# A change to a kernel

A Trainium2 kernel in raw Bass. Each change is traced through the code before it is run; then its result is given, and at the end why.

## The kernel

This version passes the check below. Parts that the changes do not touch are left out, as marked.

~~~python
from contextlib import ExitStack
import concourse.bass as bass
from concourse import mybir
P = 128
CH = 512
NT = CH // P
EPS = 1e-5
ALU = mybir.AluOpType
ACT = mybir.ActivationFunctionType
AX = mybir.AxisListType
F32 = mybir.dt.float32
I32 = mybir.dt.int32
# ... lines 13 to 19 stand in the diff
            eng.wait_ge(sem, per * c + k)
    else:
        eng.wait_ge(sem, c * per + k)
def wait_apart(eng, passed, waits):
    for sem, per, c, k in waits:
        wait(eng, sem, per, c, k)
        if not isinstance(c, int):
            eng.sem_inc(passed, 1)
def mamba_moe_kernel(nc, x, ln_g, ln_b, W_in, conv_w, conv_b, W_xproj, W_dt, b_dt, A_log, D_param, W_out,
                     Wg, bg, W1, b1, W2, b2, gamma, beta, out):
    B, L, D = x.shape
    DI = W_in.shape[1] // 2
    G = DI // P
    KD = D // P
    N = A_log.shape[1]
    R = W_dt.shape[0]
    TAPS = conv_w.shape[2]
    HALO = TAPS - 1
    NC = B * L // CH
    assert L == 2 * CH and NC % 2 == 0 and NT == 4 and G == 4 and KD == 2 and R + 2 * N == 96
    E = Wg.shape[1]
    T = NC * NT
    xf = x.rearrange("b l d -> (b l) d")
    x_t = xf.rearrange("(c i p) d -> c p i d", p=P, i=NT)
    x1_dram = nc.dram_tensor("x1_scratch", (B * L, D), F32, kind="Internal").ap()
    x1_t = x1_dram.rearrange("(c i p) d -> c p i d", p=P, i=NT)
    b_dram = nc.dram_tensor("b_scratch", (2, 2 * N, CH), F32, kind="Internal").ap()
    xs_dram = nc.dram_tensor("xs_scratch", (E * xs_region(T) + (E - 1) * P, D + 2), F32, kind="Internal").ap()
    F = W1.shape[2]
    KF = F // P
    with ExitStack() as ctx:
        NTT = 2 * T + E - 1
        ident = ctx.enter_context(nc.sbuf_tensor("ident", [P, P], F32))
        turned_h = ctx.enter_context(nc.sbuf_tensor("turned_h", [P, KD * CH], F32))
        tabi = ctx.enter_context(nc.sbuf_tensor("tile_table", [P, 2, NTT], I32))
        landed = turned_h[:, 0:NTT + 1]
        changed = turned_h[:, NTT + 1:2 * NTT + 1]
        aside = turned_h[:, 2 * NTT + 1:2 * NTT + 1 + RING]
        order = turned_h[:, 3 * NTT + 1:4 * NTT + 1].bitcast(I32)
# ... lines 59 to 66 left out
        assert E * KF * D == N * CH
        w2 = rows_c[:]
        experts = []
        for h in range(2):
            half = slice(h * E // 2, (h + 1) * E // 2)
            experts.append((w2.rearrange("p (e k d) -> p e k d", e=E, k=KF)[:, half],
                            W2[half].rearrange("e (k p) d -> p e k d", p=P)))
        w1_all = ctx.enter_context(nc.sbuf_tensor("w1_all", [P, KD * 2 * DI + (N - 4) * CH], F32))
        win_flat = w1_all[:, 0:KD * 2 * DI]
        b_rows = w1_all[:, KD * 2 * DI:]
        delta = ctx.enter_context(nc.sbuf_tensor("delta", [P, G * CH], F32))
        drive_u = ctx.enter_context(nc.sbuf_tensor("drive_u", [P, 2 * CH], F32))
        assert E * D == G * CH and E * KD * F == KD * 2 * DI + (N - 4) * CH and 2 * KD * F == KD * 2 * DI
        w1_t = W1.rearrange("e (p k) f -> p e (k f)", k=KD)
# ... lines 81 to 91 left out
        mamba_block(nc, x_t, x1_t, b_dram, ln_g, ln_b, W_in, conv_w, conv_b, W_xproj, W_dt, b_dt, A_log, D_param,
                    W_out, Wg, bg, xs_dram, ident, turned_h, tabi, landed, changed, aside, tab_e, tab_r, aside_done, scat, order, order_done, acc_dram, rows_c, experts, w_in,
                    win_flat, b_rows, delta, drive_u, expert_rows, w1_parts, w1_in, NC, D, DI, G, KD, N, R, TAPS, HALO)
        moe_block(nc, x1_dram, out.rearrange("b l d -> (b l) d").rearrange("(c i p) d -> c p i d", p=P, i=NT),
                  xs_dram, ident, tabi, aside, tab_e, tab_r, aside_done, scat, order, order_done, acc_dram,
                  w1_all, w1_in, w2, w_in, b1r, b1_in, b2b, gm, bt, small_in, NC, D, KD, E, F)
def early_tiles(nt, experts):
    return CUTS[0] * 2 * nt - experts + 1
def xs_region(tiles):
    return (tiles + 1) * P
def mamba_block(nc, x_t, x1_t, b_dram, ln_g, ln_b, W_in, conv_w, conv_b, W_xproj, W_dt, b_dt, A_log, D_param,
                W_out, Wg, bg, xs_dram, ident, turned_h, tabi, landed, changed, aside, tab_e, tab_r, aside_done, scat, order, order_done, acc_dram, rows_c, experts, w_ready,
                win_flat, b_rows, delta, drive_u, expert_rows, w1_parts, w1_in, NC, D, DI, G, KD, N, R,
# ... lines 105 to 116 left out
    T = NC * NT
    REG = xs_region(T)
    XW = D + 2
    NTT = 2 * T + E - 1
    NE = early_tiles(NT, E)
    NK = len(CUTS) + 1
    NSEG = NK * E
    PADS = E + NTT - 2 * T
# ... lines 125 to 130 left out
    with ExitStack() as ctx:
        def sb(name, shape, dt=F32):
            return ctx.enter_context(nc.sbuf_tensor(name, shape, dt))
        def sem(name):
            return ctx.enter_context(nc.semaphore(name))
        win = win_flat.rearrange("p (k n) -> p k n", k=KD)
# ... lines 137 to 143 left out
        lng = sb("lng", [P, KD])
        lnb = sb("lnb", [P, KD])
# ... lines 146 to 150 left out
        mv = sb("mv", [P, NT, 2])
        eps = sb("eps", [P, 2])
        nm = sb("nm", [P, 2, NT])
# ... lines 154 to 156 left out
        nb = sb("nb", [P, 3, 2, NT])
        sc = sb("sc", [P, 3, NT])
        hT = turned_h[:].rearrange("p (k n) -> p k n", k=KD)
# ... lines 160 to 191 left out
        wg = sb("wg", [P, KD, E])
# ... lines 193 to 198 left out
        rT = xb[:].rearrange("p i d -> p (i d)").rearrange("p (k n) -> p k n", k=KD)
# ... lines 200 to 205 left out
        seen = sb("seen", [P, E])
# ... lines 207 to 259 left out
        meta = sem("row_meta_done")
# ... lines 261 to 312 left out
        EARLY_AT = [CUTS[0] * SG + at for at in (47, 48, 50, 51)] + [(CUTS[0] + 1) * SG + at for at in range(46, 54)] + [
            c * SG + 47 for c in CUTS[1:]]
# ... lines 315 to 321 left out
        def due(at, offset, d, span=SG):
            c, rest = divmod(at - offset, span)
# ... lines 324 to 326 left out
        def there(kind, g, d, c, only):
            if only is not None:
                return c == only
            return (kind, g, d) not in [u[:3] for at, special in ((0, START), (NC - 1, END)) if c == at
                                        for u in special]
        table = [(kind, g, 0, -1, 1, 0) for kind, g in FIRST]
        for c in range(NC + 2):
            table += [(kind, g, c + d, c * SG + at, parts, lag) for kind, g, d, at, parts, lag, only in uses
                      if 0 <= c + d < NC and there(kind, g, d, c, only)]
        for u, v in zip(table[len(FIRST):], table[len(FIRST) + 1:]):
            assert u[3] + u[4] <= v[3] + v[4], (u, v)
# ... lines 338 to 388 left out
        def early_table(q):
            return proj("rank", 0, q)[0:1, 64:64 + 2 * P].rearrange("p (k t) -> p k t", k=2)[:, :, 0:NE]
# ... lines 391 to 394 left out
        def _(sync):
# ... lines 396 to 420 left out
            def load_b(q, m):
# ... lines 422 to 425 left out
                row = 2 * brow(m)
                sync.dma_start(bb[:, row:row + 2, :], b_dram[q % 2, 2 * m:2 * m + 2, :].partition_broadcast(P)
# ... lines 428 to 449 left out
            ):
                with nc.allow_non_contiguous_dma(reason="small weights"):
# ... lines 452 to 495 left out
            for j in range(E, PADS):
                r = E * REG + (j - E) * P
                sync.dma_start(xs_dram[r:r + P, :], pad).then_inc(pad_out, 16)
# ... lines 499 to 503 left out
            for e in range(E // 2):
                end_row = sync.value_load(padi[0:1, e:e + 1], min_val=0, max_val=E * REG - P)
                sync.dma_start(xs_dram[bass.ds(end_row, P), :], pad).then_inc(pad_out, 16)
# ... lines 507 to 510 left out
        def _(dve):
# ... lines 512 to 520 left out
            def stats_b(q):
# ... lines 522 to 524 left out
                for i in range(NT):
                    ins = dve.bn_aggr(mv[:, i, :], st[:, i, :])
                ins.then_inc(ln_step, 1)
            def route_step(q, j):
# ... lines 529 to 539 left out
                elif j in (2, 8):
                    ins = dve.tensor_tensor_scan(cn[:].rearrange(flat), first[:].rearrange(flat),
                                                 equals(q).rearrange(flat), 0.0, ALU.mult, ALU.add)
                elif j in (3, 9):
                    ins = dve.scalar_tensor_tensor(sel[:, j // 9], cn[:], 1.0, equals(q), ALU.is_equal, ALU.mult)
                elif j == 4:
                    ins = dve.scalar_tensor_tensor(lg[:], sel[:, 0], -3e38, logits(q), ALU.mult, ALU.add)
# ... lines 547 to 550 left out
                elif j == 7:
                    dve.wait_ge(meta, 2 * q)
                    ins = dve.tensor_tensor(ex[:], second(q), mx[:], ALU.subtract)
                elif j == 10:
                    dve.wait_ge(proj_full, full("rank", 0, q))
                    ins = dve.tensor_tensor(pick[:], sel[:], ranks(q).unsqueeze(1).broadcast_to([P, 2, NT, E]),
                                            ALU.mult)
                elif j == 11:
                    dve.wait_ge(scat, 16 * 2 * NT * q)
                    with nc.allow_low_precision(reason="one term of the sum is not zero, a row number"):
                        ins = dve.tensor_reduce(sli[:], pick[:], AX.X, ALU.add)
                else:
                    if q == CUTS[0]:
                        dve.wait_ge(tab_e, 4)
                        dve.tensor_tensor_scan(first_end[:, 1:], ones[:, 0:E], full_tiles(q), 0.0, ALU.mult, ALU.add
                                               ).then_inc(tab_e, 1)
                    if q == CUTS[0] + 1:
                        dve.tensor_copy(tabi[0:1, :, 0:NE], early_table(q)).then_inc(tab_e, 1)
# ... lines 569 to 572 left out
            def early_step(j):
                if j == 0:
                    dve.wait_ge(*routed(CUTS[0] - 1, 13))
# ... lines 576 to 583 left out
                elif j == 4:
                    dve.wait_ge(tab_e, 5)
                    ins = dve.tensor_scalar(first_end[:, 1:], first_end[:, 1:], float(NE), None, ALU.min)
# ... lines 587 to 591 left out
                elif j == 7:
                    dve.wait_ge(tab_e, 7)
                    ins = dve.tensor_scalar(first_jump[:], had[:, 0], float(-P), float(REG), ALU.mult, ALU.add)
# ... lines 595 to 597 left out
                elif j == 9:
                    dve.wait_ge(tab_e, 9)
                    ins = dve.tensor_tensor(first_jump[:], first_passed[:], first_jump[:], ALU.mult)
# ... lines 601 to 606 left out
                else:
                    dve.wait_ge(*routed(CUTS[j - 11] - 1, 13))
                    ins = count_tiles(j - 10, base)
                ins.then_inc(tab_e, 1)
            def first_conv(g):
                dve.wait_ge(*emptied("x", g, 0))
                dst = xslot(0, g)
                dve.tensor_scalar(dst, xin[:, g, 0:CH], cw[:, g, 0:1], cb[:, g:g + 1], ALU.mult, ALU.add
                                  ).then_inc(conv_step, 1)
                for k in range(1, TAPS):
                    dve.wait_ge(conv_step, TAPS * g + k)
                    dve.scalar_tensor_tensor(dst, xin[:, g, k:k + CH], cw[:, g, k:k + 1], dst, ALU.mult, ALU.add
# ... lines 619 to 623 left out
            def scan(c, g, n):
# ... lines 625 to 647 left out
                dve.tensor_tensor_scan(dst, decay, drive, init, ALU.mult, ALU.add).then_inc(scan_done, 1)
            def weigh(t, j):
# ... lines 650 to 657 left out
                dve.tensor_tensor(wd[:, s % NWD], states(k, 2), cc[:, n:n + 2, :], ALU.mult
                                  ).then_inc(wd_done, 1)
            def gate(t):
# ... lines 661 to 665 left out
                dve.tensor_tensor(z, ps_y[:], z, ALU.mult).then_inc(gated, 1)
            def last_stats():
# ... lines 668 to 673 left out
                for i in range(NT):
                    dve.wait_ge(last_step, i + 1)
                    dve.bn_aggr(mv[:, i, :], st[:, i, :]).then_inc(last_step, 1)
            def last_rows():
# ... lines 678 to 683 left out
                for i in range(2, NT):
                    ins = dve.tensor_scalar(stage[:, i, 0:D], hx[:, i, :], x_ln[:, 0, i:i + 1], x_ln[:, 1, i:i + 1],
                                            ALU.mult, ALU.add)
# ... lines 687 to 700 left out
            for g in range(G):
                for k in range(TAPS):
                    dve.tensor_scalar(taps[:, g, k, :], ident[:], cw[:, g, k:k + 1], None, ALU.mult)
                ins = dve.tensor_scalar(skipd[:, g, :], ident[:], dp[:, g:g + 1], None, ALU.mult)
# ... lines 705 to 711 left out
            for i in range(NT):
                ins = dve.tensor_scalar(hx[:, i, :], xb[:, i, :], rr[:, 1, 0, i:i + 1], nb[:, 1, 0, i:i + 1],
                                        ALU.mult, ALU.add)
            ins.then_inc(norm_done, 1)
            dve.wait_ge(a_exp, 1)
            dve.tensor_scalar(a_neg[:], a_neg[:], -1.0, None, ALU.mult).then_inc(const_done, 1)
            for g in range(2):
                add_dt(0, g)
            for at in range(STEPS):
# ... lines 721 to 735 left out
                for offset, g in ADD_DT:
                    q = due(at, offset, 1)
                    if q is not None:
                        add_dt(q, g)
                for j, offset in enumerate(STATS):
                    q = due(at, offset, 2)
                    if q is not None:
                        (stats_a, stats_b)[j](q)
                for j, offset in enumerate(ROUTE):
                    q = due(at, offset, -1)
# ... lines 746 to 749 left out
            count = [0]
            def link(ins):
                count[0] += 1
                ins.then_inc(tab_r, 1)
                dve.wait_ge(tab_r, count[0])
# ... lines 755 to 764 left out
            dve.tensor_tensor(changed[0:1, 0:NE - 1], tabi[0:1, 1, 1:NE], tabi[0:1, 1, 0:NE - 1], ALU.not_equal
                              ).then_inc(order_done, 1)
            dve.wait_ge(order_done, 1)
            dve.scalar_tensor_tensor(order[0:1, 0:NE - 1], changed[0:1, 0:NE - 1], 16.0, landed[0:1, 0:NE - 1], ALU.mult,
# ... lines 769 to 774 left out
            link(dve.tensor_tensor_scan(ends[:, 1:], ones[:, 0:NSEG], size, 0.0, ALU.mult, ALU.add))
            link(dve.tensor_tensor(ahead, earlier, ends[:, 0:NSEG], ALU.subtract))
            link(dve.scalar_tensor_tensor(begins[:, 0:NSEG].rearrange("p (k e) -> p k e", e=E),
                                          ahead.rearrange("p (k e) -> p k e", e=E), float(P),
                                          base[:].unsqueeze(1).broadcast_to([P, NK, E]), ALU.mult, ALU.add))
            link(dve.tensor_scalar(begins[:, NSEG:], ends[:, NSEG:], float(-P), float(E * REG), ALU.mult, ALU.add))
            link(dve.tensor_tensor(jump, begins[:, 1:], begins[:, 0:NSEG], ALU.subtract))
            link(dve.tensor_scalar(passed_by, ends[:, 1:], idf[:, 0, 0:1], None, ALU.is_le))
            link(dve.tensor_tensor(jump, passed_by, jump, ALU.mult))
# ... lines 784 to 786 left out
            link(dve.tensor_tensor(next_e, passed_by, next_e, ALU.mult))
            link(dve.tensor_reduce(tile_at[:, 1:2], next_e, AX.X, ALU.add))
            dve.wait_ge(rows_turned, 1)
            link(dve.tensor_copy(tabi[0:1, :, NE:], ps_y[0:1, 2:4, 0:NTT - NE]))
            dve.tensor_tensor(changed[0:1, NE:NTT - 1], tabi[0:1, 1, NE + 1:], tabi[0:1, 1, NE:NTT - 1], ALU.not_equal
                              ).then_inc(order_done, 1)
            dve.wait_ge(order_done, 3)
            dve.scalar_tensor_tensor(order[0:1, NE:NTT - 1], changed[0:1, NE:NTT - 1], 16.0, landed[0:1, NE:NTT - 1],
                                     ALU.mult, ALU.add).then_inc(order_done, 1)
        @block.gpsimd
        def _(pool):
# ... lines 798 to 807 left out
            def factors(q):
                pool.wait_ge(rs_done, 3 * q + 2)
                pool.tensor_tensor(nb[:, q % 3], rr[:, q % 3], nm[:, 0, :].unsqueeze(1).broadcast_to([P, 2, NT]),
                                   ALU.mult).then_inc(prm, 1)
            def factors_x1(q):
                pool.wait_ge(rsr_done, 2 * q + 2)
                pool.tensor_tensor(x_ln[:, 1, :], x_ln[:, 0, :], nm[:, 1, :], ALU.mult).then_inc(prm1, 1)
            def scatter(q, k, i):
                if i == 0:
                    pool.wait_ge(*routed(q, 11))
                    pool.wait_ge(meta, 2 * q + k + 1)
                if (q, k, i) == (NC - 1, 0, 0):
                    pool.wait_ge(xn_dve, 1)
                pool.indirect_dma_start(
                    out=xs_dram, out_offset=bass.IndirectOffsetOnAxis(ap=sli[:, k, i:i + 1], axis=0),
                    in_=rows_from(q, k)[:, i, :], in_offset=None).then_inc(scat, 16)
            def times_u(t):
# ... lines 825 to 831 left out
                pool.tensor_tensor(du[:, g % 2, :], dl[:, g, :], xslot(q, g), ALU.mult).then_inc(du_done, 1)
            def times_b(t, m):
                c, g = t // G, t % G
                k = t * HB + m
                row = 2 * brow(m)
# ... lines 837 to 842 left out
                pool.tensor_tensor(dbu[:, k % NBU], du[:, g % 2, :].unsqueeze(1).broadcast_to([P, 2, CH]),
                                   bb[:, row:row + 2, :], ALU.mult).then_inc(dbu_done, 1)
            def weigh(t, j):
                c, g = t // G, t % G
                n = STAGED[j]
                rows = slice(n, n + 4, 3)
                s = 3 * t + j
                pool.wait_ge(scan_done, t * N + n + 4)
                if c % 2 == 0:
                    pool.tensor_copy(carry[:, g, rows], ss[:, s % 2, :, CH - 1]).then_inc(carry_pool, 1)
# ... lines 853 to 857 left out
                pool.tensor_tensor(wp[:, s % 2], ss[:, s % 2], cc[:, rows, :], ALU.mult
# ... lines 859 to 862 left out
            for at in range(STEPS // 2):
# ... lines 864 to 870 left out
                if at == NC * G * HB + 3:
                    pool.iota(landed, pattern=[[16, (NTT + 3) // 4], [0, 4]], base=0, channel_multiplier=0,
                              allow_small_or_imprecise_dtypes=True).then_inc(counts_made, 1)
                    pool.iota(aside, pattern=[[P, RING]], base=T * P, channel_multiplier=1,
# ... lines 875 to 883 left out
                for offset, k, i in SCATTER:
                    q = due(at, offset, -1, G * HB)
# ... lines 886 to 888 left out
        def _(act):
            def set_halo(q):
# ... lines 891 to 896 left out
                else:
                    act.copy(xin[:, :, 0:HALO], xin[:, :, CH:CH + HALO]).then_inc(halo, 1)
            def inv_std(q, step):
                r = q % 3
                if step == 0:
# ... lines 902 to 904 left out
                    act.mul(nm[:, 0, :], mv[:, :, 0], -1.0)
                    act.activation(pw[:, 0, :], mv[:, :, 1], ACT.Ln, bias=eps[:, 0:1], scale=1.0 + EPS)
                    act.activation(pw[:, 1, :], mv[:, :, 1], ACT.Ln, bias=eps[:, 1:2]).then_inc(rs_done, 1)
# ... lines 908 to 915 left out
            def stats_x1(q, step):
                if q == NC - 1:
                    return
                if step == 0:
# ... lines 920 to 923 left out
                    act.mul(nm[:, 1, :], sums[:], -1.0 / D).then_inc(lnr_step, 1)
                else:
# ... lines 926 to 933 left out
                    for i in range(NT):
                        ins = act.activation(junk[:, i, 0:D], hx[:, i, :], ACT.Square, bias=nm[:, 1, i:i + 1],
                                             accum_out=sqs[:, i:i + 1])
                    ins.then_inc(lnr_step, 1)
            def inv_std_x1(q, step):
# ... lines 939 to 941 left out
                elif step == 0:
                    act.wait_ge(last_step, 2 * NT)
                    act.wait_ge(prm1, q)
                    act.mul(nm[:, 1, :], mv[:, :, 0], -1.0)
                    act.activation(pw1[:], mv[:, :, 1], ACT.Ln, bias=eps[:, 1:2]).then_inc(rsr_done, 1)
# ... lines 947 to 951 left out
            def normalise(q, tiles):
# ... lines 953 to 959 left out
                for i in tiles:
                    ins = act.activation(hx[:, i, :], xb[:, i, :], ACT.Identity, bias=nb[:, r, 0, i:i + 1],
# ... lines 962 to 975 left out
            def row_meta(q, k):
# ... lines 977 to 980 left out
                rows = rows_from(q, k)
                if k == 0:
                    act.copy(stage[:, :, D], wt[:])
                else:
                    for i in range(NT):
                        act.mul(rows[:, i, D:D + 1], ex[:, i:i + 1], wt[:, i:i + 1])
                act.copy(rows[:, :, D + 1], idf[:, 0, q * NT:(q + 1) * NT]).then_inc(meta, 1)
            def weight_exp(q, step):
# ... lines 989 to 994 left out
                else:
                    act.wait_ge(e_done, 3 * q + 2)
                    if q > 0:
                        act.wait_ge(meta, 2 * q)
                    act.activation(wt[:], den[:], ACT.Exp, scale=-1.0).then_inc(e_done, 1)
            def residual_base(q):
# ... lines 1001 to 1003 left out
                for i in range(NT):
                    ins = act.activation(hx[:, i, :], hx[:, i, :], ACT.Identity, bias=nb[:, r, 1, i:i + 1],
                                         scale=sc[:, r, i:i + 1])
                ins.then_inc(xl_done, 1)
            def empty(kind, g, q):
# ... lines 1009 to 1013 left out
                elif kind == "x":
                    if g == 0:
                        act.wait_ge(halo, q + 1)
                    act.copy(xin[:, g, HALO:], src).then_inc(taken, 1)
                elif kind == "z":
                    if g == 0 and q >= 2:
                        act.wait_ge(proj_full, full("out", 1, q - 2))
                    act.copy(zt[:, q % 2, g, :], src).then_inc(taken, 1)
# ... lines 1022 to 1027 left out
                elif kind == "dbc":
# ... lines 1029 to 1031 left out
                    act.copy(dbc[0:R + 2 * N, :], src[0:R + 2 * N, :]).then_inc(taken, 1)
                elif kind == "turnx":
# ... lines 1034 to 1037 left out
                    act.copy(rT[:, g, :], src).then_inc(taken, 1)
# ... lines 1039 to 1042 left out
                elif kind == "turnu":
                    act.wait_ge(tb_done, 2 * NTP * (q * G + g))
                    act.copy(duT[:].rearrange("p i d -> p (i d)"), src).then_inc(taken, 1)
                elif kind == "bturn":
                    act.wait_ge(dg_done, NTP * q)
                    rows = src[:, 0:NT * 2 * N].rearrange("p (i n) -> p i n", i=NT)
                    for p, b in enumerate(BMS):
                        ins = act.copy(bT[:, :, p, :], rows[:, :, 2 * b:2 * b + 2])
                    ins.then_inc(taken, 1)
                elif kind == "out" and q == NC - 1:
                    act.copy(hx[:, 2 * g:2 * g + 2, :], src.rearrange("p (i d) -> p i d", i=2)).then_inc(taken, 1)
# ... lines 1054 to 1058 left out
                else:
                    act.copy(zt[:, q % 2, :, g * P:(g + 1) * P], src.rearrange("p (i d) -> p i d", i=NT)
# ... lines 1061 to 1110 left out
            def keep(k):
                t, n = k // N, k % N
                act.wait_ge(*released(k))
                act.copy(carry[:, t % G, n:n + 2], states(k, 2)[:, :, CH - 1]).then_inc(carry_act, 1)
# ... lines 1115 to 1128 left out
            for dst, src in ((lng[:], ln_g.rearrange("(k p) -> p k", p=P)), (lnb[:], ln_b.rearrange("(k p) -> p k", p=P))):
                with nc.allow_non_contiguous_dma(reason="small weights"):
                    act.dma_start(dst, src).then_inc(w_first, 16)
            for dst, src in ((cw[:], conv_w.rearrange("(g p) o k -> p g (o k)", p=P)),
                             (dp[:], D_param.rearrange("(g p) -> p g", p=P)),
                             (cb[:], conv_b.rearrange("(g p) -> p g", p=P))):
                with nc.allow_non_contiguous_dma(reason="small weights"):
# ... lines 1136 to 1176 left out
            for at in range(STEPS):
# ... lines 1178 to 1202 left out
                for j, offset in enumerate(INV_STD):
                    q = due(at, offset, 2)
                    if q is not None:
                        inv_std(q, j)
                for j, offset in enumerate(STATS_X1):
                    q = due(at, offset, -1)
                    if q is not None:
                        stats_x1(q, j)
                for j, offset in enumerate(INV_STD_X1):
                    q = due(at, offset, -1)
# ... lines 1213 to 1218 left out
                for j, offset in enumerate(EXP_W):
                    q = due(at, offset, -1)
                    if q is not None:
                        weight_exp(q, j)
                for j, offset in enumerate(START_DIAGONALS):
                    if at == offset:
                        diagonals(0, 2 + j)
                for j, offset in enumerate(DIAGONALS):
                    q = due(at, offset, 1)
                    if q:
                        diagonals(q, j)
                for k, offset in enumerate((IDS_0, IDS_1 if at < NC * SG else IDS_0)):
                    q = due(at, offset, -1)
# ... lines 1232 to 1239 left out
            for e in range(E // 2, E):
                end_row = act.value_load(padi[0:1, e:e + 1], min_val=0, max_val=E * REG - P)
                act.dma_start(xs_dram[bass.ds(end_row, P), :], pad).then_inc(pad_out, 16)
        @block.tensor
        def _(pe):
# ... lines 1245 to 1247 left out
            def project(kind, g, q, part, parts):
# ... lines 1249 to 1259 left out
                elif kind == "x":
# ... lines 1261 to 1263 left out
                    for k in range(KD * part // parts, KD * (part + 1) // parts):
                        ins = pe.matmul(dst, win[:, k, g * P:(g + 1) * P], hT[:, k, :],
                                        start=(k == 0), stop=(k == KD - 1))
                elif kind == "z":
                    for k in range(KD * part // parts, KD * (part + 1) // parts):
                        ins = pe.matmul(dst, hT[:, k, g * P:(g + 1) * P], win[:, k, DI:2 * DI],
                                        start=(k == 0), stop=(k == KD - 1))
# ... lines 1271 to 1294 left out
                elif kind == "logit":
                    for k in range(KD):
# ... lines 1297 to 1299 left out
                    for i in range(NT):
                        for k in range(KD):
                            ins = pe.matmul(dst[:, i * E:(i + 1) * E], rT[:, k, i * P:(i + 1) * P], wg[:, k, :],
                                            start=False, stop=(k == KD - 1), skip_group_check=True)
                elif kind == "rank":
# ... lines 1305 to 1309 left out
                    if q == CUTS[0]:
                        pe.wait_ge(tab_e, 4)
                        pe.matmul(dst[:, 64:64 + E], ones[:], over[:, 0], start=False, stop=False, skip_group_check=True)
                    if q == CUTS[0] + 1:
# ... lines 1314 to 1431 left out
            for at in range(STEPS):
# ... lines 1433 to 1439 left out
                for kind, g, d, offset, parts, _, only in uses:
                    for part in range(parts):
                        q = due(at, offset + part, d)
                        if q is not None and there(kind, g, d, q - d, only):
                            project(kind, g, q, part, parts)
            pe.wait_ge(tab_r, 1)
            pe.wait_ge(gated, NC * G)
            pe.matmul(ps_y[:, 1, 0:NSEG], ones[:], over[:, 1:].rearrange("p k e -> p (k e)"), start=True, stop=True
                      ).then_inc(counts_summed, 1)
            pe.wait_ge(tab_r, 14)
            for k in range(2):
                ins = pe.matmul(ps_y[0:1, 2 + k, :], tile_at[:, k:k + 1], ident[:], start=(k == 0), stop=(k == 1),
                                skip_group_check=True)
            ins.then_inc(rows_turned, 1)
def rows_of(t, c):
    return t[c] if isinstance(c, int) else t[bass.ds(c, 1)].rearrange("c p i d -> (c p) i d")
def wait_slot(eng, sem, t, ring, slot, per=16, more=0):
    if isinstance(t, int):
        v = per * (t // ring + 1 + more)
        if v > 0:
            eng.wait_ge(sem, v)
    else:
        wait(eng, sem, per // ring, t, per * (1 + more) - per // ring * slot)
def moe_block(nc, x1_dram, out_t, xs_dram, ident, tabi, aside, tab_e, tab_r, aside_done, scat, order, order_done, acc_dram,
              w1, w1_in, w2, w_in, b1r, b1_in, b2b, gm, bt, small_in, NC, D, KD, E, F):
    KF = F // P
    T = NC * NT
    NTT = 2 * T + E - 1
    NE = early_tiles(NT, E)
# ... lines 1469 to 1475 stand in the diff
    W = CT * D
    PIECES = T // CT
    SLOTS = 4
    LOADS = 8
# ... lines 1480 to 1488 stand in the diff
        def sem(name):
            return ctx.enter_context(nc.semaphore(name))
        b1t = sb("b1_turned", [P, E * KF])
        eps = sb("r_eps", [P, 1])
        x1 = sb("r_x1", [P, T * D])
        ee = sb("ee", [P, LOADS, W])
        yn = sb("yn", [P, 4, W])
# ... lines 1496 to 1505 stand in the diff
        w1s = sb("w1_tile", [P, 2, KD, F])
        hT = sb("e_hT", [P, 2, KF, P])
        ot = sb("ot", [P, 2, D])
        ow = sb("ow", [P, RING, D])
        ps_h = ctx.enter_context(nc.psum_tensor("e_ps_h", [P, 2, 2, CH], F32))
        ps_o = ctx.enter_context(nc.psum_tensor("e_ps_o", [P, 2, CH], F32))
        ps_b = ctx.enter_context(nc.psum_tensor("e_ps_b", [P, 2, CH], F32))
        passed = sem("e_passed")
        b1_done = sem("b1_turned")
        b1_copied = sem("b1_copied")
        t_in = [sem(f"tile_loaded{i}") for i in range(RING)]
        x_turned = sem("x_turned")
        meta_copied = sem("meta_copied")
        w1_set = sem("w1_tile_set")
        h_full = sem("h_full")
        h_done = sem("h_done")
        h_act = sem("h_done_on_scalar")
        o_full = sem("o_full")
        o_done = sem("o_done")
        o_weighed = sem("o_weighed")
        idx_done = sem("idx_done")
        t_out = [sem(f"tile_stored{i}") for i in range(RING)]
        x1_in = sem("c_x1_loaded")
        x1_up = sem("x1_slices_ready")
# ... lines 1530 to 1536 stand in the diff
        done = sem("c_done")
        o_out = sem("out_stored")
        block = ctx.enter_context(nc.Block())
        def tiles(eng, body, extra, rest):
            for s in range(PEEL):
                body(s, s % RING)
            with eng.Fori(0, TURNS) as i:
                for r in range(PEEL, PEEL + RING):
                    body(i * RING + r, r % RING)
                extra(i)
            eng.wait_ge(tab_r, 15)
            for s in range(NE, NTT + LAG):
# ... lines 1549 to 1555 stand in the diff
        def pieces_at(s):
            return [c for c in range(LAST_PIECE) if PIECE_AT[c] == s] if isinstance(s, int) else []
        def real(t):
            return not isinstance(t, int) or 0 <= t < NTT
        def inner(par, j):
            return ps_h[:, par, j // 2, j % 2 * P:j % 2 * P + P]
        def there(c):
            return 0 <= c < PIECES
        def piece(c):
            return x1[:, c * W:(c + 1) * W]
        def rows_of(t, c):
            n = NT // CT
            return t[c // n][:, c % n * CT:c % n * CT + CT, :]
        def batch(c):
            return next(j for j, (first, count) in enumerate(BATCHES) if first <= c < first + count)
        def ends_batch(c):
            return there(c) and sum(BATCHES[batch(c)]) == c + 1
        def part(i):
            return x1[:, bass.ds(i * W, W)].rearrange("p (j d) -> p j d", d=D)
        @block.sync
        def _(sync):
            def load_tile(t, slot):
                if real(t):
                    off = sync.value_load(tabi[0:1, 0, bass.ds(t, 1)], min_val=0, max_val=xs_dram.shape[0] - P)
                    if isinstance(t, int) and t == 0:
                        sync.wait_ge(scat, 16 * 2 * T)
# ... lines 1582 to 1591 stand in the diff
                if there(c):
                    k = next(k for k in range(len(CUTS) + 1) if k == len(CUTS) or c < CUTS[k] * NT // CT)
                    if c == (CUTS[k - 1] * NT // CT if k else 0):
                        for slot in range(RING):
                            sync.wait_ge(t_out[slot], 16 * len(range(slot, BEFORE[k], RING)))
                    b = c % LOADS
                    if c >= LOADS:
                        sync.wait_ge(scaled, c - LOADS + 1)
                    sync.dma_start(ee[:, b].rearrange("p (i d) -> p i d", i=CT), rows_of(acc_t, c)).then_inc(c_in[b], 16)
            sync.wait_ge(tab_e, 14)
            tiles(sync, load_tile, nothing, load_piece)
        @block.vector
        def _(dve):
            dve.memset(eps[:], EPS).then_inc(x1_up, 1)
            dve.wait_ge(aside_done, 1)
            dve.wait_ge(b1_done, 1)
            dve.tensor_copy(b1t[:], ps_b[:, 0, 0:E * KF]).then_inc(b1_copied, 1)
            dve.wait_ge(b1_copied, 1)
            dve.wait_ge(small_in, 16 * 3)
# ... lines 1611 to 1619 stand in the diff
                    t = s - 1
                    e = dve.value_load(tabi[0:1, 1, bass.ds(t, 1)], min_val=0, max_val=E - 1)
                    wait(dve, h_full, 1, t, 1)
                    wait(dve, o_full, 1, t, -1)
                    for j in range(KF // 2):
                        ins = dve.tensor_scalar(hT[:, 1 - par, j, :], inner(1 - par, j),
                                                b1t[:, bass.ds(e * KF + j, 1)], 0.0, ALU.add, ALU.max)
                    ins.then_inc(h_done, 1)
                if real(s - 2):
                    t, old = s - 2, (slot + 2) % RING
                    e = dve.value_load(tabi[0:1, 1, bass.ds(t, 1)], min_val=0, max_val=E - 1)
                    wait(dve, o_full, 1, t, 1)
                    wait(dve, o_weighed, 1, t, -1)
                    dve.tensor_tensor(ot[:, par, :], ps_o[:, par, 0:D], b2b[:, bass.ds(e * D, D)], ALU.add
                                      ).then_inc(o_done, 1)
                    wait_slot(dve, t_out[old], t, RING, old, more=-1)
                    wait(dve, meta_copied, 1, t, 1)
                    dve.tensor_tensor(idx[:, old, :], meta[:, old, 1:], aside[:, old:old + 1], ALU.min
                                      ).then_inc(idx_done, 1)
                    wait(dve, o_done, 1, t, 1)
                    dve.tensor_scalar(ow[:, old, :], ot[:, par, :], meta[:, old, 0:1], None, ALU.mult
                                      ).then_inc(o_weighed, 1)
            def add_beta(i):
                dve.wait_ge(x1_in, i * 16 + 16)
                dve.tensor_tensor(part(i), part(i), bt.unsqueeze(1).broadcast_to([P, CT, D]), ALU.add
                                  ).then_inc(x1_up, 1)
            def gather(c):
                b = c % SLOTS
                dve.wait_ge(c_in[c % LOADS], 16 * (c // LOADS + 1))
                if c > 0:
                    dve.wait_ge(c_stat, 2 * c)
                for i in range(CT):
                    ins = dve.bn_stats(st[:, i, :], ee[:, c % LOADS, i * D:i * D + D])
# ... lines 1653 to 1662 stand in the diff
                    dve.wait_ge(done, c - 3)
                dve.tensor_tensor(yn[:, c % 4].rearrange("p (i d) -> p i d", d=D),
# ... lines 1665 to 1670 stand in the diff
                    scale(c - 3)
            tiles(dve, tile_step, add_beta, piece_step)
# ... lines 1673 to 1678 stand in the diff
                    t, old = s - 2, (slot + 2) % RING
                    wait_apart(pool, passed, [(o_weighed, 1, t, 1), (idx_done, 1, t, 1)])
                    if real(t - 2):
                        earlier = (old + 2) % RING
                        wait_slot(pool, t_out[earlier], t - 2, RING, earlier)
                        if not isinstance(t, int):
                            pool.sem_inc(passed, 1)
                    last = (old + 3) % RING
                    if isinstance(t, int) and (0 < t <= RING or t == NE):
                        wait_slot(pool, t_out[last], t - 1, RING, last)
                    elif real(t - 1):
                        rows = pool.value_load(order[0:1, bass.ds(t - 1, 1)], min_val=16, max_val=16 * NTT)
                        pool.wait_ge(t_out[last], rows)
                        pool.sem_inc(passed, 1)
# ... lines 1693 to 1713 stand in the diff
            tiles(pool, store_tile, nothing, piece_step)
        @block.scalar
        def _(act):
            act.preload_act_table_set("natural_log_exp_and_others")
            act.wait_ge(tab_e, 14)
            act.wait_ge(w1_in, 16 * (E - 1))
            act.wait_ge(b1_copied, 1)
            def tile_step(s, slot):
                par = slot % 2
                if real(s):
                    e = act.value_load(tabi[0:1, 1, bass.ds(s, 1)], min_val=0, max_val=E - 1)
# ... lines 1725 to 1733 stand in the diff
                    wait(act, h_full, 1, t, 1)
                    wait(act, o_full, 1, t, -1)
                    for j in range(KF // 2, KF):
                        ins = act.activation(hT[:, 1 - par, j, :], inner(1 - par, j), ACT.Relu,
                                             bias=b1t[:, bass.ds(e * KF + j, 1)])
                    ins.then_inc(h_act, 1)
                for c in pieces_at(s):
                    piece_step(c)
            def load_x1(i):
                act.wait_ge(x1_up, i + 1)
                act.dma_start(part(i), x1_dram[bass.ds(i * (CT * P), CT * P), :]
                              .rearrange("(j p) d -> p j d", p=P)).then_inc(x1_in, 16)
            def factors(j):
                c, count = BATCHES[j]
                slots = slice(c % SLOTS, c % SLOTS + count)
# ... lines 1749 to 1755 stand in the diff
            def normalise(c):
                b = c % SLOTS
                act.wait_ge(c_nb, batch(c) + 1)
                act.wait_ge(c_rs, 2 * batch(c) + 2)
                for i in range(CT):
                    ins = act.activation(ee[:, c % LOADS, i * D:i * D + D], ee[:, c % LOADS, i * D:i * D + D], ACT.Identity,
                                         bias=nb[:, b, i:i + 1], scale=rs[:, b, i:i + 1])
                ins.then_inc(normed, 1)
            def store(c):
                act.wait_ge(done, c + 1)
                act.dma_start(rows_of(out_t, c), piece(c).rearrange("p (i d) -> p i d", i=CT)).then_inc(o_out, 16)
            def piece_step(c):
                if there(c - 2):
# ... lines 1769 to 1776 stand in the diff
        def _(pe):
            pe.wait_ge(b1_in, 16)
            pe.transpose(ps_b[:, 0, 0:E * KF], b1r, ident[0:E * KF, 0:E * KF]).then_inc(b1_done, 1)
            def spin(times):
                for _ in range(times):
                    pe.matmul(ps_b[:, 1, 0:P], ident[:], ident[:], start=True, stop=True)
            pe.wait_ge(tab_e, 14)
            pe.wait_ge(w_in, 16 * 2)
            spin(14)
            def tile_step(s, slot):
                par = slot % 2
                if real(s - 1):
                    t = s - 1
                    wait(pe, x_turned, 1, t, 1)
                    wait(pe, w1_set, 1, t, 1)
                    wait(pe, h_done, 1, t, -1)
                    wait(pe, h_act, 1, t, -1)
                    for j in range(KF):
                        for k in range(KD):
                            ins = pe.matmul(inner(1 - par, j), w1s[:, 1 - par, k, j * P:(j + 1) * P],
                                            xT[:, 1 - par, :, k, :], start=(k == 0), stop=(k == KD - 1))
                    ins.then_inc(h_full, 1)
                if real(s - 2):
                    t = s - 2
                    e = pe.value_load(tabi[0:1, 1, bass.ds(t, 1)], min_val=0, max_val=E - 1)
                    wait(pe, h_done, 1, t, 1)
                    wait(pe, h_act, 1, t, 1)
                    wait(pe, o_done, 1, t, -1)
                    for k in range(KF):
                        ins = pe.matmul(ps_o[:, par, 0:D], hT[:, par, k, :],
                                        w2[:, bass.ds((e * KF + k) * D, D)], start=(k == 0), stop=(k == KF - 1))
# ... lines 1808 to 1832 left out
~~~

## The check

Each version is built for the chip and then run in the instruction-level simulator with its race detector on. The run must end, and the outputs must be finite and agree with the reference within bounds. A version can fail by a data race, a semaphore race, a deadlock, NaN or inf, wrong values, a read of memory that it has not written, or a refusal by the build. The simulator fills memory that was never written with NaN and refuses most reads of bytes that still belong to an earlier tile.

## Change 1, to the kernel above

~~~diff
--- before.py
+++ after.py
@@ -13,7 +13,7 @@
 U32 = mybir.dt.uint32
 RING = 4
 BLK = 32
-CUTS = (11, 14)
+CUTS = (8, 11, 14)
 def wait(eng, sem, per, c, k):
     if isinstance(c, int):
         if per * c + k > 0:
@@ -1469,7 +1469,7 @@
     NSEG = E * (len(CUTS) + 1)
     LAG = 2
     QB = P // BLK
-    PARTS = QB + 1
+    QW = D // QB
     PEEL = LAG + 5 + (NE - LAG - 5) % RING
     TURNS = (NE - PEEL) // RING
     CT = 2
@@ -1480,9 +1480,11 @@
     LAST_PIECE = CUTS[-1] * NT // CT
     BATCHES = [*((c, 2) for c in range(0, LAST_PIECE, 2)), *((c, 1) for c in range(LAST_PIECE, PIECES))]
     BEFORE = [CUTS[k] * 2 * NT + E - 1 for k in range(len(CUTS))] + [NTT]
-    PIECE_AT = [101 + c * 35 // LAST_PIECE for c in range(LAST_PIECE)]
+    HELD_BACK = CUTS[-2] * NT // CT
+    PIECE_AT = [BEFORE[0] + 7 + c * (BEFORE[-2] - BEFORE[0]) // HELD_BACK for c in range(HELD_BACK)]
+    PIECE_AT += [BEFORE[-2] + 7 + c * 10 // (LAST_PIECE - HELD_BACK) for c in range(LAST_PIECE - HELD_BACK)]
     acc_t = acc_dram[0:T * P, :].rearrange("(c i p) d -> c p i d", i=NT, p=P)
-    assert TURNS + NTT - NE >= PIECES and PIECE_AT[-1] < NTT + LAG
+    assert PIECES <= TURNS + PIECE_AT[0] - NE and PIECE_AT[-1] < NTT + LAG
     with ExitStack() as ctx:
         def sb(name, shape, dt=F32):
             return ctx.enter_context(nc.sbuf_tensor(name, shape, dt))
@@ -1496,10 +1498,8 @@
         st = sb("r_st", [P, CT, 6])
         mv = sb("r_mv", [P, SLOTS, CT, 2])
         rs = sb("r_rs", [P, SLOTS, CT])
-        nm = sb("r_nm", [P, SLOTS, CT])
         nb = sb("r_nb", [P, SLOTS, CT])
-        xt = sb("xt", [P, RING, QB, D // QB])
-        xm = sb("xm", [P, RING, 2])
+        xt = sb("xt", [P, RING, QB, QW + 2])
         meta = sb("e_meta", [P, RING, 2])
         idx = sb("idx", [P, RING, 1], U32)
         xT = sb("xT", [P, 2, QB, KD, BLK])
@@ -1530,7 +1530,6 @@
         c_in = [sem(f"c_loaded{i}") for i in range(LOADS)]
         c_stat = sem("c_stats")
         c_rs = sem("c_rs_done")
-        c_nm = sem("c_minus_mean")
         c_nb = sem("c_offsets")
         normed = sem("normed")
         scaled = sem("scaled")
@@ -1549,7 +1548,7 @@
                 body(s, s % RING)
                 if TURNS + s - NE < PIECES:
                     extra(TURNS + s - NE)
-            for c in range(LAST_PIECE, PIECES + 6):
+            for c in range(LAST_PIECE, PIECES + 7):
                 rest(c)
         def nothing(_):
             pass
@@ -1582,10 +1581,9 @@
                     wait_apart(sync, passed, [(x_turned, 1, t, 1 - RING), (meta_copied, 1, t, 1 - RING)])
                     rows = xs_dram[bass.ds(off, P), :].rearrange("(j b) d -> b j d", b=BLK)
                     for i in range(QB):
-                        sync.dma_start(xt[i * BLK:(i + 1) * BLK, slot], rows[:, :, i * D // QB:(i + 1) * D // QB]
+                        n = QW if i < QB - 1 else QW + 2
+                        sync.dma_start(xt[i * BLK:(i + 1) * BLK, slot, :, 0:n], rows[:, :, i * QW:i * QW + n]
                                        ).then_inc(t_in[slot], 16)
-                    with nc.allow_non_contiguous_dma(reason="a weight and a row number for each row"):
-                        sync.dma_start(xm[:, slot], xs_dram[bass.ds(off, P), D:]).then_inc(t_in[slot], 16)
                 for c in pieces_at(t):
                     load_piece(c)
             def load_piece(c):
@@ -1611,9 +1609,9 @@
             def tile_step(s, slot):
                 par = slot % 2
                 if real(s):
-                    wait_slot(dve, t_in[slot], s, RING, slot, per=16 * PARTS)
+                    wait_slot(dve, t_in[slot], s, RING, slot, per=16 * QB)
                     wait(dve, h_full, 1, s, -1)
-                    dve.transpose(xT[:, par], xt[:, slot].rearrange("p j (a k) -> p j k a", k=KD)).then_inc(x_turned, 1)
+                    dve.transpose(xT[:, par], xt[:, slot, :, 0:QW].rearrange("p j (a k) -> p j k a", k=KD)).then_inc(x_turned, 1)
                 for c in pieces_at(s):
                     piece_step(c)
                 if real(s - 1):
@@ -1653,10 +1651,18 @@
                 ins.then_inc(c_stat, 1)
                 dve.wait_ge(c_stat, 2 * c + 1)
                 if c >= SLOTS:
-                    dve.wait_ge(c_rs, 2 * batch(c - SLOTS) + 1)
+                    dve.wait_ge(c_nb, batch(c - SLOTS) + 1)
                 for i in range(CT):
                     ins = dve.bn_aggr(mv[:, b, i, :], st[:, i, :])
                 ins.then_inc(c_stat, 1)
+            def offset(j):
+                c, count = BATCHES[j]
+                slots = slice(c % SLOTS, c % SLOTS + count)
+                dve.wait_ge(c_rs, 2 * j + 2)
+                if c >= SLOTS:
+                    dve.wait_ge(normed, c + count - SLOTS)
+                dve.scalar_tensor_tensor(nb[:, slots, :], mv[:, slots, :, 0], -1.0, rs[:, slots, :], ALU.mult, ALU.mult
+                                         ).then_inc(c_nb, 1)
             def scale(c):
                 dve.wait_ge(normed, c + 1)
                 if c >= 4:
@@ -1665,6 +1671,8 @@
                                   ee[:, c % LOADS].rearrange("p (i d) -> p i d", d=D),
                                   gm.unsqueeze(1).broadcast_to([P, CT, D]), ALU.mult).then_inc(scaled, 1)
             def piece_step(c):
+                if ends_batch(c - 1):
+                    offset(batch(c - 1))
                 if there(c):
                     gather(c)
                 if there(c - 3):
@@ -1673,6 +1681,14 @@
         @block.gpsimd
         def _(pool):
             def store_tile(s, slot):
+                if real(s):
+                    wait_apart(pool, passed, [(o_weighed, 1, s, 1 - RING), (idx_done, 1, s, 1 - RING)])
+                    wait_slot(pool, t_in[slot], s, RING, slot, per=16 * QB)
+                    if not isinstance(s, int):
+                        pool.sem_inc(passed, 1)
+                    for j in range(QB):
+                        ins = pool.tensor_copy(meta[j * BLK:(j + 1) * BLK, slot, :], xt[P - BLK:, slot, j, QW:])
+                    ins.then_inc(meta_copied, 1)
                 for c in pieces_at(s):
                     piece_step(c)
                 if real(s - 2):
@@ -1693,21 +1709,11 @@
                     pool.indirect_dma_start(
                         out=acc_dram, out_offset=bass.IndirectOffsetOnAxis(ap=idx[:, old, :], axis=0),
                         in_=ow[:, old, :], in_offset=None, compute_op=ALU.add).then_inc(t_out[old], 16)
-            def offset(j):
-                c, count = BATCHES[j]
-                slots = slice(c % SLOTS, c % SLOTS + count)
-                pool.wait_ge(c_rs, 2 * j + 2)
-                pool.wait_ge(c_nm, j + 1)
-                if c >= SLOTS:
-                    pool.wait_ge(normed, c + count - SLOTS)
-                pool.tensor_tensor(nb[:, slots, :], nm[:, slots, :], rs[:, slots, :], ALU.mult).then_inc(c_nb, 1)
             def finish(c):
                 pool.wait_ge(scaled, c + 1)
                 pool.wait_ge(x1_up, c + 2)
                 pool.tensor_tensor(piece(c), piece(c), yn[:, c % 4], ALU.add).then_inc(done, 1)
             def piece_step(c):
-                if ends_batch(c - 1):
-                    offset(batch(c - 1))
                 if there(c - 4):
                     finish(c - 4)
             pool.wait_ge(order_done, 2)
@@ -1725,9 +1731,6 @@
                     wait(act, h_full, 1, s, -1)
                     act.copy(w1s[:, par].rearrange("p k f -> p (k f)"), w1[:, bass.ds(e * (KD * F), KD * F)]
                              ).then_inc(w1_set, 1)
-                    wait_slot(act, t_in[slot], s, RING, slot, per=16 * PARTS)
-                    wait(act, o_weighed, 1, s, 1 - RING)
-                    act.copy(meta[:, slot, :], xm[:, slot]).then_inc(meta_copied, 1)
                 if real(s - 1):
                     t = s - 1
                     e = act.value_load(tabi[0:1, 1, bass.ds(t, 1)], min_val=0, max_val=E - 1)
@@ -1749,7 +1752,6 @@
                 act.wait_ge(c_stat, 2 * (c + count))
                 if c >= SLOTS:
                     act.wait_ge(c_nb, batch(c + count - 1 - SLOTS) + 1)
-                act.mul(nm[:, slots, :], mv[:, slots, :, 0], -1.0).then_inc(c_nm, 1)
                 act.activation(rs[:, slots, :], mv[:, slots, :, 1], ACT.Ln, bias=eps[:]).then_inc(c_rs, 1)
                 act.wait_ge(c_rs, 2 * j + 1)
                 act.activation(rs[:, slots, :], rs[:, slots, :], ACT.Exp, scale=-0.5).then_inc(c_rs, 1)
@@ -1769,8 +1771,8 @@
                     normalise(c - 2)
                 if ends_batch(c):
                     factors(batch(c))
-                if there(c - 5):
-                    store(c - 5)
+                if there(c - 6):
+                    store(c - 6)
             tiles(act, tile_step, load_x1, piece_step)
             act.wait_ge(o_out, 16 * PIECES)
         @block.tensor
~~~

### Trace

1. The hunks, in order.
- `CUTS` goes from (11, 14) to (8, 11, 14): `NE`, `NK`, `NSEG`, `EARLY_AT`, `BEFORE` and the table code in `mamba_block` follow it.
- `PARTS` gives way to `QW = D // QB`.
- `PIECE_AT` is built in two parts around `HELD_BACK`, with a new assert.
- `nm`, `xm` and `c_nm` go; `xt` widens to `QW + 2`.
- The tail loop runs to `PIECES + 7`.
- `load_tile`: four DMAs, the last carrying columns `D:D+2`; `t_in` gains 64 per tile.
- VectorE: waits with `per=16 * QB`, transposes `xt[..., 0:QW]`, waits on `c_nb` in `gather`, takes over `offset`.
- GpSimd: four copies `xt[96:, slot, j, QW:]` into `meta`, incrementing `meta_copied`; loses `offset`.
- ScalarE: loses the `meta` copy and the `nm` multiply; `store` lags by 6.

2. Sizes. G = 4 and KD = 2 give DI = 512, D = 256. `E * D == G * CH` gives E = 8; N = 16, F = 512, KF = 4. B is not printed. The old `PIECE_AT` starts at 101, and `BEFORE[0]` was 88 + 7 = 95; `CUTS[-1]` = 14 fits NC = 16, so T = 64, NTT = 135, PIECES = 32. New values: NE = 64 − 8 + 1 = 57 (old 81), PEEL = 7 + 50 % 4 = 9, TURNS = 12, QW = 64, LAST_PIECE = 28, HELD_BACK = 22, BEFORE = [71, 95, 119, 135], NSEG = 32.

3. `PIECE_AT`: first part 78 + c·48//22, from 78 to 123 (c = 21); second part 126 + c·10//6 = 126, 127, 129, 131, 132, 134. The assert: 32 ≤ 12 + 78 − 57 = 33, and 134 < 137. It holds. `extra` runs indices 12 to 31 at s = 57 to 76, before the first piece step.

4. Do the `t_out` waits of `load_piece` close a cycle? Piece 0 (k = 0) at sync step 78 waits for stores of tiles below 71; piece 16 at step 78 + 34 = 112 waits below 95; piece 22 at step 126 waits below 119; piece 28 in the tail waits for all 135. GpSimd stores tile t at step t + 2, so tile 118 at step 120, which needs only loads sync issued earlier. Each margin is at least 7 steps, no cycle.

5. Table code under three cuts. `EARLY_AT` has 4 + 8 + 2 entries; `early_step` takes j = 12, 13 through `CUTS[j - 11]` = `CUTS[1]`, `CUTS[2]`, both valid. The late table now holds NTT − NE = 78 tiles (old 54), read as `ps_y[0:1, 2:4, 0:78]` from a transpose through `ident`, within 128 columns. The early table's 57 fits its 128 too. `tab_e` now ends one higher than before; consumers wait for 14, a value passed on the way up. With old CUTS: j = 0..12 give 13 increments, `route_step` gives 2, so 14 precedes the last `count_tiles` in both versions, by step order (j = 11 at chunk offset 53 of CUTS[0] + 1 = 9, j = 12 at chunk 11). The allocations sized by `NK` and the body of `count_tiles` are left out.

6. The load. For i = 3, n = 66: source `rows[:, :, 192:258]` of rows D + 2 = 258 wide, in bounds; destination `xt[96:128, slot, :, 0:66]`. For i < 3 columns 64:66 stay unwritten. Are they read? The transpose reads `0:QW` only, and GpSimd reads `QW:` only on partitions 96 to 127. `xt[96 + b, slot, j, 64:]` is row j·32 + b of the tile, and it goes to `meta[j·32 + b]`, the same row `xm` held. Values agree.

7. `t_in` counts. Four DMAs × 16 = 64 per tile. `wait_slot` for int s gives 64·(s//4 + 1): s = 0 → 64, s = 5 → 128. For register s: 16·s + 64 − 16·slot; s = 9, slot 1 → 192 = 64·3. The next load to that slot waits on `x_turned` and `meta_copied` ≥ t − 3, and both producers come after their `t_in` wait, so no later increments meet an earlier wait.

8. The removed ScalarE block carried waits on `t_in` and `o_weighed`. GpSimd repeats both and adds `idx_done` ≥ s − 3, which covers the read `meta[:, old, 1:]` of tile s − 4. Cycle? GpSimd step s needs VectorE step s − 2; VectorE step s needs `meta_copied` of tile s − 2, given at GpSimd step s − 2. No cycle. `w1_set` keeps its own `h_full` wait.

9. The four copies carry one increment, on the last. They write disjoint partitions of `meta` and read what a DMA wrote, not each other's output. The Trainium skill, GPSIMD Engine Reference, states that consecutive Pool instructions are no barrier between cores, and that an instruction completes when all eight cores signal, idle ones included; each core takes its queue in order, so the last copy's completion follows each core's share of the earlier ones. The readers on VectorE are then ordered.

10. Are the copies legal operands? Source partitions 96 to 127 go to 0–31, 32–63, 64–95, 96–127. All starts are multiples of 32, SBUF only, fp32, 4-byte aligned. The same page says each core works on its native 16 partitions for ordinary compute, yet also speaks of a Pool instruction reading partitions another core wrote, and lists cores 0–1 reaching all quadrants, cores 2–3 quadrants 1 and 3. Cores 4–5 reach quadrants 0 and 2 only, on the addressing path, which it calls irrelevant for elementwise work. Whether a quadrant-shifted copy is refused, the Trainium skill does not say. No printed rule is broken; this remains the open risk.

11. `offset` on VectorE. In `piece_step(c)` it comes before `gather(c)`. Batch 0 = pieces 0, 1: `offset(0)` at c = 2 waits `c_rs` ≥ 2, from `factors(0)` at ScalarE's c = 1, which waited `c_stat` ≥ 4; that chain orders the read of `mv` after `bn_aggr`. Inputs `mv` and `rs` both start at partition 0. Result −mean·rs, as before. Overwrite of `nb`: batch 2 (c = 4) waits `normed` ≥ 2, normalise(1) at ScalarE's c = 3, which needs `c_nb` ≥ 1 only. Last: `offset(batch(31))` at c = 32 waits `normed` ≥ 28.

12. Overwrite of `mv`: `gather(4)` waits `c_nb` ≥ batch(0) + 1 = 1, incremented earlier on the same engine at c = 2; that offset waited `c_rs` ≥ 2, so the Ln read of `mv` is done as well. `gather(28)`: batch(24) + 1 = 13, issued at c = 26. `gather(31)`: batch(27) + 1 = 14, at c = 28. Overwrite of `rs`: `factors(2)` waits `c_nb` ≥ batch(1) + 1 = 2. For c = 28: batch(24) + 1 = 13, covering slot 0's reader. Closed.

13. `store(c − 6)`: the tail runs to c = 38, so piece 31 is stored at 37; all 32 stores meet `o_out` = 512. `finish(31)` runs at 35. ScalarE at c = 3 normalises piece 1 before VectorE's `scale(1)` at c = 4; no wait points backward.

14. Space: `xt` grows by 128 bytes, `xm` and `nm` free 64; the `NK` tables grow by a few hundred bytes at most. Small.

15. No race, cycle or unwritten read shows in the printed lines. The riskiest new access is the GpSimd copy across quadrants; its ordering is closed by `wait_slot(pool, t_in[slot], ...)` and the `o_weighed`/`idx_done` waits, its legality stays open, as does the unseen table code for three cuts. The forecast is a pass.

Verdict before the run: it passes the check (chance of passing: 62 in 100).

### Result

The version failed with a data race.

~~~text
RaceCondition: Serialization hazard (Pool instruction with Q7 core 0 reading SBUF partitions 96-111 then Pool instruction with Q7 core 6 reading SBUF partitions 96-111): the earlier instruction is Pool instruction #919 and engine Pool is only synchronized with Pool instructions through #911 when the current instruction issues; two Q7 cores both reading, or both writing, the same 16 SBUF partitions at the same time can corrupt data and hang the Pool engine (seen on trn2 hardware). Make the Pool engine wait for the earlier instruction's completion before it issues the current one.
Earlier instruction:
I-33328 :  PL TensorCopy out=[dt.float32@e_meta_set+772:[[8, 32], [1, 2]]] in=[dt.float32@xt_set+102166:[[1056, 32], [1, 2]]]  update:S[meta_copied]++1
Current instruction:
I-33333 :  PL DMACopy out=[dt.float32@acc_scratch_set:[[256, 8704], [1, 256]]] in=[dt.float32@ow_set:[[1024, 128], [1, 256]], dt.uint32@idx_set:[[4, 128], [1, 1]], R[Pool_last_index_33331]] queue=qPoolDynamic mode=Copy oob_is_err=True cce_op=AluOpType.add single_packet=False ant_dge_precooked=False  update:S[tile_stored0]+=16
~~~

## Trying a fix

The earlier instruction is the j = 3 copy of slot 2: its input starts at partition 96, so Q7 core 0 reads 96-111. The current one is the accumulate DMA of slot 0, whose 128-partition operands put 96-111 on core 6. At step 2, `o_weighed` >= 1 proves only tile 0's copies (#911); tiles 1 and 2 follow (#915, #919). The change's `pool.tensor_copy` lines set it off. Waiting on `meta_copied` covers one direction only: the next copies also follow a DMA or `finish` counted from partition 0, and `order` skips the wait for a store within one expert. VectorE has no Q7 cores, already waits for `t_in`, and holds both readers of `meta`. A repair must move the copies there and protect `meta` of tile s - 4.

~~~diff
--- before.py
+++ after.py
@@ -1613,4 +1613,9 @@
                     wait(dve, h_full, 1, s, -1)
                     dve.transpose(xT[:, par], xt[:, slot, :, 0:QW].rearrange("p j (a k) -> p j k a", k=KD)).then_inc(x_turned, 1)
+                    wait(dve, o_weighed, 1, s, 1 - RING)
+                    wait(dve, idx_done, 1, s, 1 - RING)
+                    for j in range(QB):
+                        ins = dve.tensor_copy(meta[j * BLK:(j + 1) * BLK, slot, :], xt[P - BLK:, slot, j, QW:])
+                    ins.then_inc(meta_copied, 1)
                 for c in pieces_at(s):
                     piece_step(c)
@@ -1682,12 +1687,4 @@
         def _(pool):
             def store_tile(s, slot):
-                if real(s):
-                    wait_apart(pool, passed, [(o_weighed, 1, s, 1 - RING), (idx_done, 1, s, 1 - RING)])
-                    wait_slot(pool, t_in[slot], s, RING, slot, per=16 * QB)
-                    if not isinstance(s, int):
-                        pool.sem_inc(passed, 1)
-                    for j in range(QB):
-                        ins = pool.tensor_copy(meta[j * BLK:(j + 1) * BLK, slot, :], xt[P - BLK:, slot, j, QW:])
-                    ins.then_inc(meta_copied, 1)
                 for c in pieces_at(s):
                     piece_step(c)
~~~

The printed Pool work of `moe_block` again counts its cores from partition 0, so this mismatch is gone. VectorE reads `xt` after its `t_in` wait; tile s - 3 was weighed at step s - 1, so waits for s - 3 completions cannot block, and they release the slot of tile s - 4. `meta_copied` still rises once per tile and no space is added. Remaining risks are a fault hidden behind this one, chiefly in the left-out table code for three cuts, and the shifted copies on VectorE. A pass is likelier. Chance of passing: 77 in 100.

The patched version passed the check.

The run confirms that the message came from the Pool copies; the patched version was not run on a chip. The patch cures the fault but gives up the Pool placement: VectorE takes four more copies per tile. "A repair must move the copies there" is too strong: Pool waits on both sides of the copies would also order them. The added `idx_done` wait was not tested alone.

## Why change 1 failed

The message gives the rule: two Q7 cores must not both read, or both write, the same 16 partitions at once. The cores are counted from the operand's start partition. Before the change, the Pool neighbours printed around the store, `finish` and `offset`, started at partition 0 as it does, so each core kept its own partitions. The message reports corruption and hangs on trn2 hardware, so a chip is at risk.

The trace in hindsight. No step set the new copies against the next Pool instruction, `pool.indirect_dma_start`. Step 9 compared the four copies only with each other ("read what a DMA wrote, not each other's output") and with VectorE's readers, not with other Pool reads.

Step 10 saw the start at partition 96 but treated it as a question of refusal: "No printed rule is broken". It did not work out which core reads which partitions. Step 15 then declared "its ordering is closed", using waits that precede the copies and say nothing of what follows them.

The printed `store_tile` shows that before the store Pool waits for nothing that follows the copies of step s; its second `wait_apart` reaches only tile s − 2. The patched version leaves no copy on Pool there, so that gap no longer matters.

Step 12 has a slip: "`factors(2)` waits `c_nb` ≥ batch(1) + 1 = 2". Piece 1 is in batch 0, so the value is 1, which still covers `offset(0)`, VectorE's reader of those `rs` slots.

Two smaller counts are also off, and neither closes a cycle. Step 4's "at least 7 steps" is one too many when counted from the step of the store: tile 70 is stored at step 72 and piece 0 is loaded at step 78. Step 8's "GpSimd step s needs VectorE step s − 2" holds for the waits of the copies only: the store in the same Pool step waits for `o_weighed` of tile s − 2, which VectorE gives at its step s.

To carry over. When a change adds or moves a GpSimd instruction, or removes a wait between two of them, count the Q7 cores of ordinary compute from the start partition of each operand and compare the partitions each core reads or writes with those of the Pool instructions around it that Pool has not waited for, indirect DMAs like this one included. Where two cores meet on the same 16 partitions, even as two readers, look for a Pool wait on the earlier instruction's completion.
